# A change to a kernel

A Trainium2 kernel in raw Bass. Each change is traced through the code before it is run; then its result is given, and at the end why.

## The inputs

From the reference program:

~~~python
kernel_name = 'mk_decoder_preln_d2_seqx_r8_9e7971'
~~~

The reference program's inputs, by name, type and shape:

~~~text
x: float32 [4, 512, 128]
ctx_1024: float32 [4, 77, 128]
L0_attn_qkv_w: float32 [128, 384]
L0_attn_qkv_b: float32 [384]
L0_attn_qn_scale: float32 [8]
L0_attn_qn_bias: float32 [8]
L0_attn_kn_scale: float32 [8]
L0_attn_kn_bias: float32 [8]
L0_attn_ttt_gate: float32 [128, 512]
L0_attn_ttt_val: float32 [128, 512]
L0_attn_ttt_proj: float32 [512, 128]
L0_attn_proj_w: float32 [128, 128]
L0_attn_proj_b: float32 [128]
L0_xattn_Wq: float32 [128, 128]
L0_xattn_bq: float32 [128]
L0_xattn_Wk: float32 [128, 128]
L0_xattn_bk: float32 [128]
L0_xattn_Wv: float32 [128, 128]
L0_xattn_bv: float32 [128]
L0_xattn_Wo: float32 [128, 128]
L0_xattn_bo: float32 [128]
L0_ffn_w_up: float32 [512, 128]
L0_ffn_w_down: float32 [128, 512]
L1_attn_Wc: float32 [1280, 128]
L1_attn_bc: float32 [1280]
L1_attn_Wo: float32 [128, 1024]
L1_attn_bo: float32 [128]
L1_xattn_Wq: float32 [128, 512]
L1_xattn_Wkv: float32 [128, 1024]
L1_xattn_Wout: float32 [512, 128]
L1_xattn_gm: float32 [128]
L1_xattn_bm: float32 [128]
L1_xattn_gl: float32 [128]
L1_xattn_bl: float32 [128]
L1_ffn_Wq: float32 [16, 128, 8]
L1_ffn_Wk: float32 [16, 128, 8]
L1_ffn_Wv: float32 [16, 128, 8]
L1_ffn_gate_W: float32 [128, 8]
L1_ffn_W1: float32 [8, 128, 512]
L1_ffn_b1: float32 [8, 512]
L1_ffn_W2: float32 [8, 512, 128]
L1_ffn_b2: float32 [8, 128]
L1_ffn_ln1_g: float32 [128]
L1_ffn_ln1_b: float32 [128]
L1_ffn_ln2_g: float32 [128]
L1_ffn_ln2_b: float32 [128]
~~~

## The kernel

This version passes the check below. Parts that the changes do not touch are left out, as marked.

~~~python
import numpy as np
import concourse.bass as bass
from concourse import mybir
from contextlib import ExitStack
F32 = mybir.dt.float32
BF16 = mybir.dt.bfloat16
F32R = mybir.dt.float32r
U32 = mybir.dt.uint32
ALU = mybir.AluOpType
ACT = mybir.ActivationFunctionType
AX = mybir.AxisListType
BATCH, SEQ, D = 4, 512, 128
P = 128
QT = SEQ // P
TILES = BATCH * QT
CTX = 77
HEADS, HD = 16, 8
PAIRS = 8
GROUPS, LANE = 4, 32
# ... lines 20 to 25 left out
XK = SEQ + CTX
# ... lines 27 to 30 left out
def decoder_kernel(nc, x, ctx_1024, qkv_w, qkv_b, qn_scale, qn_bias, kn_scale, kn_bias, ttt_gate, ttt_val,
# ... lines 32 to 35 left out
    with stack:
        def sb(name, shape, dt=F32):
            return stack.enter_context(nc.sbuf_tensor(name, shape, dt))
        def sem(name):
            return stack.enter_context(nc.semaphore(name))
        X = sb("X", [P, TILES, D])
        ident = sb("ident", [P, P])
        ident_bf = sb("ident_bf", [P, P], BF16)
        causal_bf = sb("causal_bf", [P, P], BF16)
        head_mask = sb("head_mask", [P, HEADS])
# ... lines 46 to 50 left out
        W0T = sb("W0T", [P, 3, D])
        WoA = sb("WoA", [P, GROUPS, D])
        SEL = sb("SEL", [P, GROUPS, D + HEADS])
        upT = sb("upT", [P, HID])
        downT = sb("downT", [P, M, D])
        WcT = sb("WcT", [P, 1280])
        Wo1T = sb("Wo1T", [P, 8, D])
        Wq1 = sb("Wq1", [P, 512])
        Wkv1 = sb("Wkv1", [P, 1024])
        Wout1 = sb("Wout1", [P, 4, D])
        WF = sb("WF", [P, 3, HEADS, HD])
        gateW = sb("gateW", [P, E])
        W1 = sb("W1", [P, E, HID])
        W2 = sb("W2", [P, E, M, D])
        b2r = sb("b2r", [E, D])
# ... lines 66 to 68 left out
        bc = sb("bc", [P, 7, D])
        BV0, BO0, BO1, G1, C1, G2, C2 = range(7)
        BROW = sb("BROW", [P, 1024], F32R)
        CT_all = sb("CT_all", [P, BATCH, CTX])
        CN_all = sb("CN_all", [P, BATCH, CTX])
        with nc.sbuf_tensor("PARTS", [P, 4, SEQ], F32R) as PARTS:
            pass
        PTA = sb("PTA", [P, 7680])
        OTA = sb("OTA", [P, 4096])
# ... lines 78 to 80 left out
        VA = sb("VA", [P, 4096])
        VPA = sb("VPA", [P, 2048])
        QXA = sb("QXA", [P, 2048])
        PB = sb("PB", [P, 2, XK])
        YN = sb("YN", [P, QT, D])
        Y2 = sb("Y2", [P, QT, D])
        YT = sb("YT", [P, SEQ])
        YF = sb("YF", [P, QT, D])
        CT = sb("CT", [P, CTX])
        CN = sb("CN", [P, CTX])
        st = sb("st", [P, QT, 6])
        mv = sb("mv", [P, QT, 2])
        var = sb("var", [P, QT])
        rstd = sb("rstd", [P, QT])
# ... lines 95 to 101 left out
        row_mask = sb("row_mask", [P, 2])
        negmax = sb("negmax", [P, 2, 2, QT])
        maxparts = sb("maxparts", [P, 2, QT, 2, 2], F32R)
        ones_col = sb("ones_col", [P, 1])
# ... lines 106 to 112 stand in the diff
        upraw = QXA[:, 0:512]
        downraw = QXA[:, 512:1024]
        ctxraw = QXA[:, 1024:1536].rearrange("p (b d) -> p b d", b=4)
        ctxn = QXA[:, 1536:2048].rearrange("p (b d) -> p b d", b=4)
        wcraw = PTA[:, 0:1280]
# ... lines 118 to 124 stand in the diff
        proj = KMA[:, 1408:1920].rearrange("p (m d) -> p m d", m=M)
        projT = KMA[:, 1920:2432]
        pw = KMA[:, 2432:2560]
# ... lines 128 to 134 left out
        QTall = OTA[:, 0:2048]
        Kn = PTA[:, 0:2048].rearrange("p (t d) -> p t d", d=D)
        KTall = PTA[:, 2048:4096]
        Vn = PTA[:, 4096:6144].rearrange("p (t d) -> p t d", d=D)
        sg = [VA[:, 0:512], VA[:, 512:1024]]
        t1 = [VA[:, 1024:1536], VA[:, 1536:2048]]
        us = [VA[:, 2048:2560], VA[:, 2560:3072]]
        dg = VA[:, 3072:3584]
        du = VA[:, 3584:4096]
        hh = [OTA[:, 2048:2560], OTA[:, 2560:3072]]
        ww = [OTA[:, 3072:3584], OTA[:, 3584:4096]]
# ... lines 146 to 149 left out
        nx = [PTA[:, 6144 + 512 * i:6656 + 512 * i] for i in range(3)]
        nxT = [VA[:, 512 * i:512 * i + 512] for i in range(3)]
# ... lines 152 to 155 left out
        qkvs = VA[:, 0:1024].rearrange("p (t w d) -> p t w d", t=QT, w=2)
        kraw = VA[:, 1024:1536].rearrange("p (t d) -> p t d", t=QT)
        sq4 = VA[:, 2048:3072]
        fh = VA[:, 0:2048].rearrange("p (m n) -> p m n", m=M)
        foT = VA[:, 2048:2560]
        fsg = VA[:, 2560:3584].rearrange("p (k n) -> p k n", k=2)
# ... lines 162 to 165 left out
        s_x, s_w0, s_wt, s_wr, s_out = (sem(n) for n in ("x_loaded", "raw_loaded", "ttt_loaded", "rest_loaded", "stored"))
        s_const = sem("consts_ready")
        s_pad, s_absum, s_thr, s_tern = (sem(n) for n in ("pads_ready", "abs_sums", "abs_total", "ternary_ready"))
        s_tr, s_ev = sem("prep_transposed"), sem("prep_evacuated")
        class Norm:
            def __init__(self, name):
                self.var, self.rstd, self.done = sem(name + "_var"), sem(name + "_rstd"), sem(name + "_done")
        n_ctx, n_in, n_b = Norm("ctx_ln"), Norm("in_ln"), Norm("batch_ln")
        def ln_vector(dve, norm, n, srcs, dsts, rows=P):
            for j, s in enumerate(srcs):
                nc.vector.bn_stats(st[0:rows, j, :], s)
            dve.drain()
            for j in range(len(srcs)):
                nc.vector.bn_aggr(mv[0:rows, j, :], st[0:rows, j, :])
            dve.drain()
            k = len(srcs)
# ... lines 182 to 190 stand in the diff
                .then_inc(norm.rstd, 1)
        prep = []
        def group(srcs, dst, rows=P, after=None):
            prep.append((srcs, dst, rows, after))
        group([vrow[:, :]], V[:, :], NVEC, None)
        group([w0raw[:, i, :] for i in range(3)], W0T[:, :, :])
# ... lines 197 to 202 left out
        group([ctxraw[0:CTX, b, :] for b in range(BATCH)], CT_all[:, :, :], CTX)
        group([wo0pad[:, j, :, :] for j in range(4)], WoA[:, :, :], P, "pads")
        group([idpad[:, j, :, :] for j in range(4)], SEL[:, :, 0:D], P, "pads")
        group([ctxn[0:CTX, b, :] for b in range(BATCH)], CN_all[:, :, :], CTX, "ctx")
        group([ternq[:, 0, i * P:(i + 1) * P] for i in range(4)], upT[:, :], P, "tern")
        group([ternq[:, 1, i * P:(i + 1) * P] for i in range(4)], downT[:, :, :], P, "tern")
# ... lines 209 to 215 stand in the diff
        s_rowdone = sem("row_done")
        (s_scores, s_max, s_exp, s_norm, s_turned, s_moved, s_values, s_outs) = (
            sem(w) for w in ("scores_ready", "maxima_ready", "exp_ready", "probs_normalised", "probs_turned", "probs_T_ready",
# ... lines 219 to 265 left out
        def attention_vector(dve, b, a, maximum, normalise, copy_out):
# ... lines 267 to 270 left out
            done = 0
            for i in range(U + 1):
# ... lines 273 to 278 left out
                if i == a.group * (done + 1) + 4:
                    out_of(done)
                    done += 1
            for v in range(done, a.groups):
                out_of(v)
        GH = GROUPS
        a0 = Attention(None, 16, 4, 2, lambda k: k // 4 - 1 if k % 4 == 0 and k >= 8 else 0)
        ax = Attention(a0, 32, 8, 1, lambda k: (k // 4 - 3) // 2 + 1 if k % 4 == 0 and k >= 12 else 0)
        (m_parts, m_picked, m_stacked, m_keys, m_scores, m_max, m_split, m_turned, m_rows, m_scoresT, m_exp, m_acc01, m_acc23,
         m_acc, m_sums, m_inv, m_spread, m_norm, m_values, m_outs) = (sem("m_" + w) for w in (
# ... lines 289 to 470 left out
        def paired_vector(dve, b, a, values=None):
# ... lines 472 to 476 left out
            def split_maxima(s):
# ... lines 478 to 481 left out
                Vv.tensor_tensor(maxparts[:, s % 2, :, :, 1], nm, maxparts[:, s % 2, :, :, 0].bitcast(F32), ALU.subtract)                    .then_inc(m_split, 1)
# ... lines 483 to 520 left out
        def paired_pool(pool, b, a):
            g = nc.gpsimd
            def keys(s):
                for e in range(2):
                    rows = slice(LANE * e, LANE * (e + 1))
                    g.tensor_tensor(KRING[rows, (2 * s + e) % 6, :], KSTACK[rows, s, :],
                                    ones_col[rows, 0:1].to_broadcast([LANE, SEQ]), ALU.mult).then_inc(m_keys, 1)
# ... lines 528 to 549 left out
        s_b_k, s_b_v, s_b_q, s_b_ks, s_b_vs, s_b_qs, s_b_km, s_b_o = (sem("x0_" + n) for n in (
            "k", "v", "q", "k_biased", "v_biased", "q_scaled", "k_masked", "out"))
        s_c_u, s_c_g, s_c_r1, s_c_T, s_c_Ts, s_c_o, s_c_x = (sem("ffn_" + n) for n in (
            "up", "gelu", "rms", "turned", "moved", "down", "added"))
        s_d_q, s_d_qb, s_d_v, s_d_vx, s_d_vs, s_d_o = (sem("a1_" + n) for n in (
            "qk", "qk_biased", "v", "v_sloped", "v_ready", "out"))
        s_e_q, s_e_qs, s_e_k, s_e_ks, s_e_v, s_e_vs, s_e_o = (sem("x1_" + n) for n in (
            "q", "q_ready", "k", "k_masked", "v", "v_ready", "out"))
        s_f_q, s_f_qs, s_f_v, s_f_vs, s_f_o, s_f_y, s_f_g, s_f_gs, s_f_d, s_f_e, s_f_c, s_f_cT, s_f_cTs, s_f_b2, s_f_acc0 = (
            sem("f1_" + n) for n in ("qk", "qk_ready", "v", "v_ready", "attn", "y_ready", "gate", "logits",
                                     "top_gap", "top_exp", "combine", "combine_turned", "combine_T", "b2", "acc_started"))
        s_f_h, s_f_hs, s_f_dn, s_f_acc = (sem("moe_" + n) for n in ("hidden", "relu", "down", "added"))
        PSF = PSUM[:, :, :].rearrange("p b n -> p (b n)")
        VP = VPA[:, :].rearrange("p (t h c) -> p t h c", t=QT, h=HEADS)
# ... lines 564 to 567 left out
        KM0 = KMA[:, 0:HEADS * CTX].rearrange("p (h k) -> p h k", h=HEADS)
        KSTACK = OTA[0:64, :].rearrange("p (s k) -> p s k", s=PAIRS)
        acc01 = [QXA[:, 0:1024], PB[:, :, :].rearrange("p r n -> p (r n)")[:, 0:1024]]
# ... lines 571 to 573 left out
        PT0 = PTA[:, 0:4096].rearrange("p (r g q) -> p r g q", r=2, g=4)
        PTe = PTA[:, :].rearrange("p (r k q) -> p r k q", r=3, k=5)
        OT = OTA[:, :].rearrange("p (g q) -> p g q", q=SEQ)
        V1 = VA[:, :].rearrange("p (k n) -> p k n", k=QT)
        VX = VA[:, 0:2560].rearrange("p (k n) -> p k n", k=5)
        HC = VA[:, 0:2048].rearrange("p (t n) -> p t n", t=QT)
        HTC = PTA[:, 0:2048].rearrange("p (t n) -> p t n", t=QT)
        HE = PTA[:, 0:4096].rearrange("p (r m n) -> p r m n", r=2, m=M)
# ... lines 582 to 596 left out
        s_yT, s_yTs = sem("in_transposed"), sem("in_yT_ready")
        s_qkv, s_qkvb, s_ss, s_nrm, s_qk = (sem(n) for n in ("qkv_ready", "qkv_biased", "head_sums", "head_norms", "qk_ready"))
        s_qkT, s_qkTs, s_kn, s_sqr, s_uc = (sem(n) for n in ("qk_transposed", "qkT_stored", "k_stored", "qk_squared", "value_copied"))
        s_gu, s_sig, s_t, s_h, s_w = (sem(n) for n in ("gu_ready", "sigmoid_ready", "silu_ready", "h_ready", "w_ready"))
        s_hT, s_hTs, s_pred, s_dp, s_dpT, s_dpTs, s_dh, s_dgu = (sem(n) for n in (
            "hT_ready", "hT_stored", "pred_ready", "dpred_ready", "dpredT_ready", "dpredT_stored", "dh_ready", "dgu_ready"))
        s_grad, s_gs, s_sq, s_tot, s_tots, s_nrt, s_x0 = (sem(n) for n in (
            "grads_ready", "grads_stored", "square_sums", "square_total", "total_stored", "norm_ready", "x_scaled"))
        s_xt0, s_xt0s = sem("ns_xT_ready"), sem("ns_xT_stored")
        s_A, s_As, s_A2, s_B, s_XN, s_XTN, s_XNs, s_XTNs, s_upd = (sem(n) for n in (
            "ns_A", "ns_A_stored", "ns_A2", "ns_B", "ns_X", "ns_XT", "ns_X_stored", "ns_XT_stored", "weights_updated"))
        s_fg, s_fu, s_fs, s_ft, s_fh, s_fo, s_fos, s_fy, s_fx = (sem(n) for n in (
            "f_gate", "f_val", "f_sigmoid", "f_silu", "f_h", "f_o", "f_oT", "f_y", "f_x"))
        @block.sync
        def _(sp):
            def load(dst, src, s):
                sp.dma_start(dst, src).then_inc(s, 16)
            load(X[:, :, :], x.rearrange("b (t p) d -> p (b t) d", p=P), s_x)
            for i, w in enumerate((x1_gm, x1_bm, x1_gl, x1_bl, x0_bq, x0_bk)):
                load(vrow[i:i + 1, :], w.rearrange("(o d) -> o d", o=1), s_w0)
            load(vrow[6:8, :], a1_bc[0:256].rearrange("(o d) -> o d", o=2), s_w0)
            load(vrow[8:40, :], f1_b1.rearrange("e (m d) -> (e m) d", d=D), s_w0)
            for i, w in enumerate((qn_scale, qn_bias, kn_scale, kn_bias)):
                load(vrow[40 + i:41 + i, :].rearrange("o (h d) -> o h d", d=HD),
                     w.rearrange("(o d) -> o d", o=1).unsqueeze(1).to_broadcast([1, HEADS, HD]), s_w0)
            for i, w in enumerate((x0_Wq, x0_Wk, x0_Wv, x0_Wo)):
                load(w0raw[:, i, :], w, s_w0)
# ... lines 624 to 630 stand in the diff
            load(wqkv, qkv_w, s_wt)
            load(gate, ttt_gate, s_wt)
            load(val, ttt_val, s_wt)
            load(pw, proj_w, s_wt)
            load(bqkv, qkv_b.partition_broadcast(P), s_wt)
            load(bproj, proj_b.partition_broadcast(P), s_wt)
            load(kscale8, kn_scale.partition_broadcast(P), s_wt)
# ... lines 638 to 643 stand in the diff
            for i, w in enumerate((f1_Wq, f1_Wk, f1_Wv)):
                load(WF[:, i, :, :], w.rearrange("h d f -> d h f"), s_wr)
            load(gateW[:, :], f1_gate, s_wr)
            load(b2r[:, :], f1_b2, s_wr)
            load(W1[:, :, :], f1_W1.rearrange("e d f -> d e f"), s_wr)
            load(W2[:, :, :, :].rearrange("p e m d -> p (e m) d"), f1_W2.rearrange("e (m p) d -> p (e m) d", p=P), s_wr)
            with sp.Fori(0, BATCH) as b:
                sp.wait_ge(s_rowdone, b + 1)
# ... lines 652 to 658 stand in the diff
            g.memset(ident[:, :], 0.0)
            g.memset(ones[:, :], 1.0)
            g.memset(head_mask[:, :], 1.0)
# ... lines 662 to 667 left out
            g.memset(scratch, 0.0)
            g.memset(SEL[:, :, D:D + HEADS], 0.0)
            g.memset(row_mask[:, :], 1.0)
            g.iota(iota_i[:, :], pattern=[[1, E]], base=0, channel_multiplier=0)
# ... lines 672 to 677 left out
            g.affine_select(out=ident[:, :], in_=ident[:, :], compare_op=ALU.not_equal, fill=1.0, base=0,
                            pattern=[[-1, P]], channel_multiplier=1)
            g.affine_select(out=head_mask[:, :], in_=head_mask[:, :], compare_op=ALU.is_ge, fill=0.0, base=0,
# ... lines 681 to 686 stand in the diff
                                channel_multiplier=4)
                g.affine_select(out=pk, in_=pk, compare_op=ALU.not_equal, fill=1.0, base=2 + i, pattern=[[-1, 578]],
                                channel_multiplier=4)
# ... lines 690 to 716 stand in the diff
                for t in range(TILES):
                    n, par = step * TILES + t, t % 2
                    pool.wait_ge(s_t, n + 1)
# ... lines 720 to 724 left out
                    g.tensor_tensor(ww[par], ww[par], zz, ALU.subtract)
# ... lines 726 to 728 left out
                pool.wait_ge(s_tots, step + 1)
                g.tensor_tensor(sm[:, 8:11], sm[:, 4:7], pos_half[:, 0:3], ALU.pow).then_inc(s_nrt, 1)
            def next_row(n):
# ... lines 732 to 737 stand in the diff
                ln = iter(range(2, NLN + 2))
                def norm():
                    ln_pool(pool, n_b, b * NLN + next(ln))
                norm()
# ... lines 742 to 744 left out
                norm()
                paired_pool(pool, b, full)
                norm()
                norm()
                norm()
                paired_pool(pool, b, causal)
                norm()
                next_row(b + 1)
                norm()
                norm()
            pool.wait_ge(s_rowdone, BATCH)
        @block.tensor
        def _(pe):
            T = nc.tensor
            pe.wait_ge(s_const, 1)
            pe.wait_ge(s_w0, N_W0)
            pe.wait_ge(s_absum, 1)
            T.matmul(bank(7, 2), ones[:, :], sm[:, 0:2], start=True, stop=True).then_inc(s_thr, 1)
            for i, (srcs, dst, rows, after) in enumerate(prep):
# ... lines 764 to 770 stand in the diff
                    pe.wait_ge(s_ev, i - 6)
                for j, s in enumerate(srcs):
                    last = T.transpose(PSUM[:, i % 7, j * rows:(j + 1) * rows], s, ident[0:rows, 0:rows])
                last.then_inc(s_tr, 1)
# ... lines 775 to 782 stand in the diff
                for j in range(QT):
                    T.matmul(PSUM[:, 1 + j, 0:384], YT[:, j * P:(j + 1) * P], wqkv, start=True, stop=True)\
                        .then_inc(s_qkv, 1)
                for w in range(2):
                    pe.wait_ge(s_qk, c + 1)
                    for j in range(QT):
                        last = T.transpose(PSUM[:, 5 + w, j * P:(j + 1) * P], qkvs[:, j, w, :], ident[:, :])
                    last.then_inc(s_qkT, 1)
            pe.wait_ge(s_qkTs, 2 * BATCH)
            pe.wait_ge(s_kn, BATCH)
            with pe.Fori(0, STEPS) as step:
# ... lines 794 to 801 left out
                for t in range(TILES):
                    n, par = step * TILES + t, t % 2
                    pe.wait_ge(s_h, n + 1)
                    for m in range(M):
                        last = T.transpose(PSUM[:, 2, m * P:(m + 1) * P], hh[par][:, m * P:(m + 1) * P], ident[:, :])
# ... lines 807 to 817 left out
                    T.transpose(PSUM[:, 3, 128:256], dp, ident[:, :]).then_inc(s_dpT, 1)
# ... lines 819 to 824 left out
                for i in range(3):
                    pe.wait_ge(s_x0, step * 3 + i + 1)
                    for m in range(M):
                        last = T.transpose(PSUM[:, 1 + i, m * P:(m + 1) * P], nx[i][:, m * P:(m + 1) * P], ident[:, :])
# ... lines 829 to 852 left out
            with pe.Fori(0, BATCH) as c:
# ... lines 854 to 863 left out
                last.then_inc(s_fo, 1)
                pe.wait_ge(s_fos, c + 1)
                for j in range(QT):
# ... lines 867 to 874 stand in the diff
                pe.wait_ge(s_ctx, n + 1)
# ... lines 876 to 889 stand in the diff
            with pe.Fori(0, BATCH) as b:
                lns = iter(range(2, NLN + 2))
                trs = iter(range(2, NTR + 2))
# ... lines 893 to 901 stand in the diff
                        for k in range(n):
                            last = T.matmul(PSUM[:, dst, j * P:(j + 1) * P], OT[:, k, j * P:(j + 1) * P], weights[:, k, :],
                                            start=(k == 0), stop=(k == n - 1))
                    last.then_inc(s, 1)
                def turn4(k):
                    for c in range(4):
                        last = T.transpose(PSUM[:, 2 + k % 2, c * P:(c + 1) * P], PB[:, k % 2, c * P:(c + 1) * P], ident[:, :])
# ... lines 909 to 911 left out
                def score(i):
                    j, t = i // 4, i % 4
                    return T.matmul(bank(i % 2, 4 * CTX), QS[:, t * P:(t + 1) * P], KM0[:, 4 * j:4 * j + 4, :],
                                    start=True, stop=True)
                def turn(k):
                    for g in range(GH):
                        last = T.transpose(PSUM[0:CTX, 2 + k % 2, g * P:(g + 1) * P], PB[:, k % 2, g * CTX:(g + 1) * CTX],
                                           ident[:, :])
                    return last
                def value(v):
                    for g in range(GH):
                        last = T.matmul(PSUM[g * LANE:(g + 1) * LANE, 4 + v % 2, :], VP[0:CTX, 0, 4 * v + g, :],
                                        PT0[0:CTX, v % 2, g, :], start=True, stop=True)
# ... lines 925 to 927 left out
                project(6, GROUPS, WoA, s_b_o)
                turn_rows(YN)
                for t in range(QT):
                    T.matmul(bank(t), YT[:, t * P:(t + 1) * P], upT[:, :], start=True, stop=True).then_inc(s_c_u, 1)
                for t in range(QT):
# ... lines 933 to 935 left out
                    for m in range(M):
                        last = T.transpose(PSUM[:, 4 + t % 2, m * P:(m + 1) * P], HC[:, t, m * P:(m + 1) * P], ident[:, :])
# ... lines 938 to 944 left out
                turn_rows(YN)
                T.matmul(bank(1), WcT[:, P:2 * P], YT[:, :], start=True, stop=True).then_inc(s_d_q, 1)
                T.matmul(bank(0), WcT[:, 0:P], YT[:, :], start=True, stop=True).then_inc(s_d_q, 1)
                def project_values(n):
# ... lines 949 to 952 left out
                    T.matmul(bank(6 + n % 2), KRING[96:128, 0, 0:P], BROW[96:128, 512 * (n % 2):512 * (n % 2 + 1)],
# ... lines 954 to 1007 left out
                def value(v):
                    for c in range(5):
                        rows = P if c < 4 else CTX
# ... lines 1011 to 1049 left out
                pe.wait_ge(s_f_y, b + 1)
# ... lines 1051 to 1092 left out
        def _(act):
# ... lines 1094 to 1108 left out
            with act.Fori(0, BATCH) as c:
# ... lines 1110 to 1112 left out
                A.activation(sq4, VA[:, 0:1024], ACT.Square).then_inc(s_sqr, 1)
# ... lines 1114 to 1161 left out
            def context_keys(n):
                act.wait_ge(s_b_k, n + 1)
                A.activation(KT0[:, 0:CTX], bank(7, CTX), ACT.Identity, bias=V[:, BK0:BK0 + 1]).then_inc(s_b_ks, 1)
            def first_queries(n):
# ... lines 1166 to 1168 left out
                A.activation(QS, bank(6), ACT.Identity, scale=HD ** -0.5, bias=vs[:, 0:1]).then_inc(s_b_qs, 1)
            context_keys(0)
            first_queries(0)
            with act.Fori(0, BATCH) as b:
                trs = iter(range(2, NTR + 2))
                def rows_T(scale=None, bias=None):
                    act.wait_ge(s_bT, b * NTR + next(trs))
# ... lines 1176 to 1207 left out
                A.activation(Qraw, bank(0), ACT.Identity, scale=HD ** -0.5, bias=vs[:, 1:2]).then_inc(s_d_qb, 1)
# ... lines 1209 to 1217 left out
                for c in range(5):
                    rows = P if c < 4 else CTX
                    act.wait_ge(s_e_v, b * 5 + c + 1)
                    A.activation(VX[0:rows, c, :], PSUM[0:rows, c, :], ACT.Copy).then_inc(s_e_vs, 1)
                def move(k):
                    h, t = k // 4, k % 4
                    A.activation(PTe[0:CTX, h % 3, 4, t * P:(t + 1) * P], PSUM[0:CTX, 7, 0:P], ACT.Copy)
# ... lines 1225 to 1231 left out
                A.activation(Qraw, bank(0), ACT.Copy, scale=D ** -0.5).then_inc(s_f_qs, 1)
# ... lines 1233 to 1252 left out
            act.wait_ge(s_rowdone, BATCH)
        @block.vector
        def _(dve):
            Vv = nc.vector
            def head_groups(ap):
                return ap.rearrange("p t w (h d) -> p (t w h) d", d=HD)
            dve.wait_ge(s_w0, N_W0)
# ... lines 1260 to 1262 left out
            Vv.tensor_scalar(sm[:, 2:4], bank(7, 2), 0.5 / (HID * D), None, ALU.mult)
# ... lines 1264 to 1266 left out
            for i, w in enumerate((upraw, downraw)):
                Vv.tensor_scalar(tern[:, i, :], w, sm[:, 2 + i:3 + i], None, ALU.is_gt)
                dve.drain()
                Vv.scalar_tensor_tensor(tern[:, i, :], w, sm[:, 4 + i:5 + i], tern[:, i, :], ALU.is_lt, ALU.subtract)
                dve.drain()
                Vv.scalar_tensor_tensor(tern[:, i, :], tern[:, i, :], -1.0, w, ALU.mult, ALU.subtract)
                dve.drain()
                last = Vv.tensor_tensor(ternq[:, i, :], tern[:, i, :], w, ALU.add)
# ... lines 1275 to 1289 stand in the diff
            for dst, src in ((kscale, kscale8), (kbias, kbias8)):
                Vv.tensor_copy(dst.rearrange("p (h d) -> p h d", d=HD), src.unsqueeze(1).to_broadcast([P, HEADS, HD]))
            with dve.Fori(0, BATCH) as c:
                ln_vector(dve, n_in, c + 1, [X[:, bass.ds(c * QT + j, 1), :].rearrange("p o d -> p (o d)") for j in range(QT)],
                          [YN[:, j, :] for j in range(QT)])
# ... lines 1295 to 1301 left out
                Vv.tensor_reduce(normw[:, 0:128], sq4.rearrange("p (g d) -> p g d", d=HD), AX.X, ALU.add).then_inc(s_ss, 1)
# ... lines 1303 to 1307 left out
                g3 = VA[:, 0:1024].rearrange("p (g d) -> p g d", d=HD)
                Vv.tensor_tensor(g3, g3, normw[:, 0:128].unsqueeze(2).to_broadcast([P, P, HD]), ALU.mult).then_inc(s_qk, 1)
                dve.drain()
                Vv.tensor_tensor(kraw, qkvs[:, :, 1, :], kscale.unsqueeze(1).to_broadcast([P, QT, D]), ALU.mult)
                dve.drain()
                Vv.tensor_tensor(Kn[:, bass.ds(c * QT, QT), :], kraw, kbias.unsqueeze(1).to_broadcast([P, QT, D]), ALU.add)\
                    .then_inc(s_kn, 1)
                dve.wait_ge(s_qkTs, 2 * c + 2)
            with dve.Fori(0, STEPS) as step:
# ... lines 1317 to 1327 left out
                for t in range(TILES):
# ... lines 1329 to 1332 left out
                    Vv.tensor_tensor(dp, bank(3, P), Vn[:, t, :], ALU.subtract)
                    dve.drain()
                    Vv.tensor_scalar(dp, dp, 2.0 / (TILES * P * D), None, ALU.mult).then_inc(s_dp, 1)
# ... lines 1336 to 1370 left out
            with dve.Fori(0, BATCH) as c:
# ... lines 1372 to 1379 left out
                xs = X[:, bass.ds(c * QT, QT), :]
# ... lines 1381 to 1383 left out
                Vv.tensor_tensor(xs, xs, Y2[:, :, :], ALU.add).then_inc(s_fx, 1)
            Vv.memset(VPA[:, :], 0.0)
            dve.drain()
            Vv.memset(VP[:, :, :, HD:HD + 1], 1.0).then_inc(s_zero, 1)
            dve.wait_ge(s_wr, N_WR)
            dve.drain()
            def context_values(n):
                dve.wait_ge(s_b_v, n + 1)
                Vv.tensor_tensor(VP[0:CTX, 0, :, 0:HD], PSUM[0:CTX, 6, 0:P].rearrange("p (h d) -> p h d", d=HD),
                                 bc[0:CTX, BV0, :].rearrange("p (h d) -> p h d", d=HD), ALU.add).then_inc(s_b_vs, 1)
            def context_masked(n):
                dve.wait_ge(s_b_ks, n + 1)
                Vv.tensor_tensor(KM0, KT0[:, 0:CTX].unsqueeze(1).to_broadcast([P, HEADS, CTX]),
                                 head_mask[:, :].unsqueeze(2).to_broadcast([P, HEADS, CTX]), ALU.mult).then_inc(s_b_km, 1)
# ... lines 1398 to 1405 left out
            with dve.Fori(0, BATCH) as b:
                lns = iter(range(2, NLN + 2))
                xs = X[:, bass.ds(b * QT, QT), :]
# ... lines 1409 to 1412 left out
                def norm(src, dst):
                    dve.drain()
                    ln_vector(dve, n_b, b * NLN + next(lns), src, dst)
                def rows(i):
                    return bc[:, i, :].unsqueeze(1).to_broadcast([P, QT, D])
# ... lines 1418 to 1438 left out
                def normalise(k):
                    Vv.reciprocal(rinv[:, k % 2, :], rsum[:, k % 2, :])
                    dve.drain()
                    p3 = PB[:, k % 2, 0:4 * CTX].rearrange("p (g k) -> p g k", g=4)
                    return Vv.tensor_tensor(p3, p3, rinv[:, k % 2, :].unsqueeze(2).to_broadcast([P, 4, CTX]), ALU.mult)
                attention_vector(dve, b, a0, maximum, normalise, lambda v: Vv.tensor_copy(OT[:, v, :], bank(4 + v % 2)))
                dve.wait_ge(s_b_o, b + 1)
                Vv.tensor_tensor(Y2[:, :, :], tok(6), rows(BO0), ALU.add)
                dve.drain()
                Vv.tensor_tensor(xs, xs, Y2[:, :, :], ALU.add)
                norm([xt(j) for j in range(QT)], tiles(YN))
                dve.drain()
                for j in range(QT):
                    last = Vv.tensor_tensor_reduce(out=KMA[:, j * P:(j + 1) * P], in0=YN[:, j, :], in1=YN[:, j, :], scale=1.0,
# ... lines 1453 to 1455 left out
                Vv.tensor_scalar(root[:, 0, :], root[:, 0, :], float(D) ** -0.5, 1e-8, ALU.mult, ALU.add)
# ... lines 1457 to 1471 left out
                norm([xt(j) for j in range(QT)], tiles(YN))
# ... lines 1473 to 1482 left out
                Vv.tensor_tensor(xs, xs, YN[:, :, :], ALU.add)
                dve.wait_ge(s_d_o, b + 1)
                Vv.tensor_tensor(Y2[:, :, :], PSUM[:, 2:6, 0:D], rows(BO1), ALU.add)
                dve.drain()
                Vv.scalar_tensor_tensor(Y2[:, :, :], Y2[:, :, :], SLOPE, Y2[:, :, :], ALU.mult, ALU.max)
                dve.drain()
                Vv.tensor_tensor(xs, xs, Y2[:, :, :], ALU.add)
                norm([xt(j) for j in range(QT)], tiles(YN))
                norm(tiles(YN), tiles(Y2))
# ... lines 1492 to 1500 left out
                Vv.tensor_tensor(xs, tok(7), xs, ALU.add)
                norm([xt(j) for j in range(QT)], tiles(YN))
                for i, raw in ((1, Kraw), (0, Qraw)):
                    dve.wait_ge(s_f_qs, 2 * b + 2 - i)
                    split(i, raw)
                dve.wait_ge(s_f_v, b + 1)
# ... lines 1507 to 1512 stand in the diff
                for j in range(QT):
                    Vv.tensor_tensor(Y2[:, j, :].rearrange("p (h d) -> p h d", d=HD), bank(2 + j, D).rearrange("p (h d) -> p h d", d=HD),
                                     rsums[:, j, :].unsqueeze(2).to_broadcast([P, HEADS, HD]), ALU.mult)
                norm(tiles(Y2), tiles(Y2))
# ... lines 1517 to 1525 stand in the diff
                for j in range(QT):
                    Vv.max(top[:, j, :], logit[:, j, :])
                dve.drain()
                for j in range(QT):
                    Vv.max_index(topi[:, j, :], top[:, j, :], logit[:, j, :])
                Vv.tensor_tensor(tw[:, 0, :], top[:, :, 1], top[:, :, 0], ALU.subtract).then_inc(s_f_d, 1)
# ... lines 1532 to 1546 left out
                Vv.tensor_copy(Y2[:, :, :], tok(6))
                for e in range(E):
                    dve.drain()
                    dve.wait_ge(s_f_dn, b * E + e + 1)
                    for j in range(QT):
                        last = Vv.scalar_tensor_tensor(Y2[:, j, :], PSUM[:, 4 + e % 2, j * P:(j + 1) * P], comb[:, j, e:e + 1],
                                                       Y2[:, j, :], ALU.mult, ALU.add)
                    last.then_inc(s_f_acc, 1)
# ... lines 1555 to 1560 stand in the diff
                norm(tiles(Y2), tiles(Y2))
# ... lines 1562 to 1572 stand in the diff
        "L0_xattn_Wo", "L0_xattn_bo", "L0_ffn_w_up", "L0_ffn_w_down", "L1_attn_Wc", "L1_attn_bc", "L1_attn_Wo",
        "L1_attn_bo", "L1_xattn_Wq", "L1_xattn_Wkv", "L1_xattn_Wout", "L1_xattn_gm", "L1_xattn_bm", "L1_xattn_gl",
        "L1_xattn_bl", "L1_ffn_Wq", "L1_ffn_Wk", "L1_ffn_Wv", "L1_ffn_gate_W", "L1_ffn_W1", "L1_ffn_b1",
        "L1_ffn_W2", "L1_ffn_b2", "L1_ffn_ln1_g", "L1_ffn_ln1_b", "L1_ffn_ln2_g", "L1_ffn_ln2_b"]
def kernel(**inputs):
# ... lines 1578 to 1587 left out
    out = nc.dram_tensor("out_dram", (BATCH, SEQ, D), F32, kind="ExternalOutput").ap()
# ... lines 1589 to 1591 left out
~~~

## The check

Each version is built for the chip and then run in the instruction-level simulator with its race detector on. The run must end, and the outputs must be finite and agree with the reference within bounds. A version can fail by a data race, a semaphore race, a deadlock, NaN or inf, wrong values, a read of memory that it has not written, or a refusal by the build. The simulator fills memory that was never written with NaN and refuses most reads of bytes that still belong to an earlier tile.

## Change 1, to the kernel above

~~~diff
--- before.py
+++ after.py
@@ -106,7 +106,7 @@
         rsums = sb("rsums", [P, QT, HEADS])
         ones = YF[:, 0, :]
         vrow = Y2[0:NVEC, 0, :]
-        scratch = VA[:, 0:1155]
+        scratch = OTA[:, 2048:3203]
         w0raw = VPA[:, 0:512].rearrange("p (w d) -> p w d", w=4)
         wo0pad = VPA[:, 512:1024].rearrange("p (j g c) -> p j g c", j=4, g=4)
         idpad = VPA[:, 1024:1536].rearrange("p (j g c) -> p j g c", j=4, g=4)
@@ -118,7 +118,7 @@
         wo1raw = PTA[:, 1280:2304]
         tern = PTA[:, 2304:3328].rearrange("p (w n) -> p w n", w=2)
         ternq = PTA[:, 3328:4352].rearrange("p (w n) -> p w n", w=2)
-        biasraw = PTA[:, 4352:5376]
+        biasraw = PB[:, :, :].rearrange("p r n -> p (r n)")[:, 0:1024]
         wqkv = KMA[:, 0:384]
         gate = KMA[:, 384:896]
         val = KMA[:, 896:1408]
@@ -182,9 +182,8 @@
             nc.vector.tensor_scalar(var[0:rows, 0:k], mv[0:rows, 0:k, 1], LN_EPS, None, ALU.add).then_inc(norm.var, 1)
             dve.wait_ge(norm.rstd, n)
             for j, (s, d) in enumerate(zip(srcs, dsts)):
-                last = nc.vector.tensor_scalar(d, s, mv[0:rows, j, 0:1], rstd[0:rows, j:j + 1],
-                                               ALU.subtract, ALU.mult)
-            last.then_inc(norm.done, 1)
+                nc.vector.tensor_scalar(d, s, mv[0:rows, j, 0:1], rstd[0:rows, j:j + 1], ALU.subtract, ALU.mult)\
+                    .then_inc(norm.done, 1)
         def ln_pool(pool, norm, n, rows=P, k=QT):
             pool.wait_ge(norm.var, n)
             nc.gpsimd.tensor_tensor(rstd[0:rows, 0:k], var[0:rows, 0:k], neg_half[0:rows, 0:k], ALU.pow)\
@@ -209,7 +208,7 @@
         NPREP = len(prep)
         NLN = 8
         NTR = 6
-        s_zero = sem("value_pads_zero")
+        s_zero, s_brow = sem("value_pads_zero"), sem("value_bias_ready")
         s_ctx = sem("context_row_ready")
         s_bT, s_bTs = sem("rows_transposed"), sem("rows_T_ready")
         s_pow, s_powd = sem("square_sums_ready"), sem("roots_ready")
@@ -624,7 +623,6 @@
             load(proj, ttt_proj.rearrange("(m p) d -> p m d", p=P), s_w0)
             load(wcraw.rearrange("p (t d) -> p t d", d=D), a1_Wc.rearrange("(t p) d -> p t d", p=P), s_w0)
             load(wo1raw, a1_Wo, s_w0)
-            load(biasraw[96:128, :], a1_bc[256:1280].partition_broadcast(32), s_w0)
             load(ctxraw[0:CTX, :, :], ctx_1024.rearrange("b s d -> s b d"), s_w0)
             load(upraw.rearrange("p (t d) -> p t d", d=D), w_up.rearrange("(t p) d -> p t d", p=P), s_w0)
             load(downraw, w_down, s_w0)
@@ -638,6 +636,7 @@
             load(kbias8, kn_bias.partition_broadcast(P), s_wt)
             for i, w in enumerate((x0_bv, x0_bo, a1_bo, f1_g1, f1_c1, f1_g2, f1_c2)):
                 load(bc[:, i, :], w.partition_broadcast(P), s_wr)
+            load(biasraw[96:128, :], a1_bc[256:1280].partition_broadcast(32), s_wr)
             load(Wq1[:, :], x1_Wq, s_wr)
             load(Wkv1[:, :], x1_Wkv, s_wr)
             load(Wout1[:, :, :], x1_Wout.rearrange("(m p) d -> p m d", p=P), s_wr)
@@ -652,7 +651,7 @@
                 sp.dma_start(out[bass.ds(b, 1), :, :].rearrange("o (t p) d -> p (o t) d", p=P),
                              X[:, bass.ds(b * QT, QT), :]).then_inc(s_out, 16)
             sp.wait_ge(s_out, 16 * BATCH)
-        N_W0, N_WT, N_WR = 16 * 23, 16 * 8, 16 * 17
+        N_W0, N_WT, N_WR = 16 * 22, 16 * 8, 16 * 18
         @block.gpsimd
         def _(pool):
             g = nc.gpsimd
@@ -681,6 +680,25 @@
                             pattern=[[-HD, HEADS]], channel_multiplier=1)
             g.affine_select(out=causal_bf[:, :], in_=causal_bf[:, :], compare_op=ALU.is_ge, fill=MASKED, base=0,
                             pattern=[[-1, P]], channel_multiplier=1)
+            g.affine_select(out=SEL[:, :, D:D + HEADS], in_=SEL[:, :, D:D + HEADS], compare_op=ALU.not_equal, fill=1.0, base=-HD,
+                            pattern=[[P, GROUPS], [-LANE, HEADS]], channel_multiplier=1)
+            g.affine_select(out=row_mask[:, :], in_=row_mask[:, :], compare_op=ALU.is_ge, fill=0.0, base=-96,
+                            pattern=[[-2, 2]], channel_multiplier=1)
+            pool.drain()
+            g.affine_select(out=row_mask[:, :], in_=row_mask[:, :], compare_op=ALU.is_ge, fill=0.0, base=97,
+                            pattern=[[2, 2]], channel_multiplier=-1)
+            pool.drain()
+            g.affine_select(out=head_mask[:, :], in_=head_mask[:, :], compare_op=ALU.is_ge, fill=0.0, base=HD - 1,
+                            pattern=[[HD, HEADS]], channel_multiplier=-1)
+            g.tensor_copy(ident_bf[:, :], ident[:, :])
+            g.tensor_scalar(idpad[:, :, :, 0:HD], ident[:, :].rearrange("p (j g c) -> p j g c", j=4, g=4),
+                            1.0, None, ALU.mult).then_inc(s_const, 1)
+            pool.drain()
+            pool.wait_ge(s_w0, N_W0)
+            g.tensor_copy(wo0pad[:, :, :, 0:HD], w0raw[:, 3, :].rearrange("p (j g c) -> p j g c", j=4, g=4))\
+                .then_inc(s_pad, 1)
+            ln_pool(pool, n_ctx, 1, CTX)
+            pool.drain()
             pq, pk = scratch[:, 0:577], scratch[:, 577:1155]
             for i in range(2):
                 g.affine_select(out=pq, in_=pq, compare_op=ALU.not_equal, fill=1.0, base=1 + 2 * i, pattern=[[-1, 577]],
@@ -690,27 +708,9 @@
                 pool.drain()
             g.tensor_copy(PICKQ[:, :], pq)
             g.tensor_copy(PICKK[:, :], pk)
-            g.affine_select(out=SEL[:, :, D:D + HEADS], in_=SEL[:, :, D:D + HEADS], compare_op=ALU.not_equal, fill=1.0, base=-HD,
-                            pattern=[[P, GROUPS], [-LANE, HEADS]], channel_multiplier=1)
-            g.affine_select(out=row_mask[:, :], in_=row_mask[:, :], compare_op=ALU.is_ge, fill=0.0, base=-96,
-                            pattern=[[-2, 2]], channel_multiplier=1)
-            pool.drain()
-            g.affine_select(out=row_mask[:, :], in_=row_mask[:, :], compare_op=ALU.is_ge, fill=0.0, base=97,
-                            pattern=[[2, 2]], channel_multiplier=-1)
-            pool.drain()
             for i in range(6):
                 g.tensor_copy(KRING[:, i, :], row_mask[:, i % 2:i % 2 + 1].to_broadcast([P, SEQ]))
             pool.drain()
-            g.affine_select(out=head_mask[:, :], in_=head_mask[:, :], compare_op=ALU.is_ge, fill=0.0, base=HD - 1,
-                            pattern=[[HD, HEADS]], channel_multiplier=-1)
-            g.tensor_copy(ident_bf[:, :], ident[:, :])
-            g.tensor_scalar(idpad[:, :, :, 0:HD], ident[:, :].rearrange("p (j g c) -> p j g c", j=4, g=4),
-                            1.0, None, ALU.mult).then_inc(s_const, 1)
-            pool.wait_ge(s_const, 1)
-            pool.wait_ge(s_w0, N_W0)
-            g.tensor_copy(wo0pad[:, :, :, 0:HD], w0raw[:, 3, :].rearrange("p (j g c) -> p j g c", j=4, g=4))\
-                .then_inc(s_pad, 1)
-            ln_pool(pool, n_ctx, 1, CTX)
             with pool.Fori(0, BATCH) as c:
                 ln_pool(pool, n_in, c + 1)
             with pool.Fori(0, STEPS) as step:
@@ -732,6 +732,18 @@
                 row = n % BATCH
                 g.tensor_copy(CT[:, :], CT_all[:, bass.ds(row, 1), :].rearrange("p o s -> p (o s)"))
                 g.tensor_copy(CN[:, :], CN_all[:, bass.ds(row, 1), :].rearrange("p o s -> p (o s)")).then_inc(s_ctx, 1)
+            tail = slice(96, 128)
+            pool.drain()
+            pool.wait_ge(s_wr, N_WR)
+            g.tensor_copy(BROW[tail, :], biasraw[tail, :])
+            pool.drain()
+            g.tensor_tensor(biasraw[tail, :], biasraw[tail, :], BROW[tail, :].bitcast(F32), ALU.subtract)
+            pool.drain()
+            g.tensor_tensor(biasraw[tail, :], biasraw[tail, :], ident[tail, 97:98].to_broadcast([32, 1024]), ALU.mult)
+            g.tensor_tensor(BROW[tail, :], BROW[tail, :].bitcast(F32), ident[tail, 96:97].to_broadcast([32, 1024]), ALU.mult)
+            pool.drain()
+            g.tensor_tensor(BROW[tail, :], BROW[tail, :].bitcast(F32), biasraw[tail, :], ALU.add).then_inc(s_brow, 1)
+            pool.drain()
             next_row(0)
             ln_pool(pool, n_b, 1)
             with pool.Fori(0, BATCH) as b:
@@ -764,7 +776,7 @@
                 if after == "pads":
                     pe.wait_ge(s_pad, 1)
                 if after == "ctx":
-                    pe.wait_ge(n_ctx.done, 1)
+                    pe.wait_ge(n_ctx.done, BATCH)
                 if after == "tern":
                     pe.wait_ge(s_tern, 1)
                 if i >= 7:
@@ -775,8 +787,8 @@
             pe.wait_ge(s_ev, NPREP)
             pe.wait_ge(s_wt, N_WT)
             with pe.Fori(0, BATCH) as c:
-                pe.wait_ge(n_in.done, c + 1)
                 for j in range(QT):
+                    pe.wait_ge(n_in.done, c * QT + j + 1)
                     last = T.transpose(PSUM[:, 0, j * P:(j + 1) * P], YN[:, j, :], ident[:, :])
                 last.then_inc(s_yT, 1)
                 pe.wait_ge(s_yTs, c + 1)
@@ -867,8 +879,10 @@
                     last = T.matmul(PSUM[:, 5, j * P:(j + 1) * P], foT[:, j * P:(j + 1) * P], pw, start=True, stop=True)
                 last.then_inc(s_fy, 1)
                 pe.wait_ge(s_fx, c + 1)
-            def turn_tiles(src):
+            def turn_tiles(src, norm=None):
                 for j in range(QT):
+                    if norm is not None:
+                        pe.wait_ge(n_b.done, QT * (norm - 1) + (j + 1))
                     last = T.transpose(PSUM[:, 7, j * P:(j + 1) * P], src[:, j, :], ident[:, :])
                 last.then_inc(s_bT, 1)
             def project_context(n):
@@ -876,14 +890,14 @@
                 T.matmul(bank(7, CTX), W0T[:, 1, :], CT[:, :], start=True, stop=True).then_inc(s_b_k, 1)
                 T.matmul(PSUM[0:CTX, 6, 0:P], CT[:, :], W0T[:, 2, :], start=True, stop=True).then_inc(s_b_v, 1)
             def turn_first(n, norm):
-                pe.wait_ge(n_b.done, norm)
                 pe.wait_ge(s_b_ks, n + 1)
                 pe.wait_ge(s_b_vs, n + 1)
-                turn_tiles(YN)
+                turn_tiles(YN, norm)
             def project_queries(n):
                 pe.wait_ge(s_bTs, n * NTR + 1)
                 T.matmul(bank(6), W0T[:, 0, :], YT[:, :], start=True, stop=True).then_inc(s_b_q, 1)
             pe.wait_ge(s_zero, 1)
+            pe.wait_ge(s_brow, 1)
             project_context(0)
             turn_first(0, 1)
             project_queries(0)
@@ -893,9 +907,8 @@
                 def turn_rows(src, norm_done=True, extra=0):
                     for _ in range(extra):
                         next(lns)
-                    if norm_done:
-                        pe.wait_ge(n_b.done, b * NLN + next(lns))
-                    turn_tiles(src)
+                    norm = b * NLN + next(lns)
+                    turn_tiles(src, norm if norm_done else None)
                     pe.wait_ge(s_bTs, b * NTR + next(trs))
                 def project(dst, n, weights, s):
                     for j in range(QT):
@@ -1275,15 +1288,6 @@
             last.then_inc(s_tern, 1)
             ln_vector(dve, n_ctx, 1, [ctxraw[0:CTX, b, :] for b in range(BATCH)],
                       [ctxn[0:CTX, b, :] for b in range(BATCH)], CTX)
-            tail = slice(96, 128)
-            Vv.tensor_copy(BROW[tail, :], biasraw[tail, :])
-            dve.drain()
-            Vv.tensor_tensor(biasraw[tail, :], biasraw[tail, :], BROW[tail, :].bitcast(F32), ALU.subtract)
-            dve.drain()
-            Vv.tensor_scalar(biasraw[tail, :], biasraw[tail, :], ident[tail, 97:98], None, ALU.mult)
-            dve.drain()
-            Vv.scalar_tensor_tensor(BROW[tail, :], BROW[tail, :].bitcast(F32), ident[tail, 96:97], biasraw[tail, :],
-                                    ALU.mult, ALU.add)
             dve.wait_ge(s_wt, N_WT)
             dve.wait_ge(s_x, 16)
             dve.wait_ge(s_ev, NPREP)
@@ -1507,6 +1511,7 @@
                 Vv.tensor_copy(VP[:, :, :, 0:HD].rearrange("p t h d -> p (t h) d"),
                                bank(6).rearrange("p (g d) -> p g d", d=HD)).then_inc(s_f_vs, 1)
                 paired_vector(dve, b, causal)
+                Vv.tensor_tensor(YF[:, :, :], YN[:, :, :], rows(C1), ALU.add)
                 dve.wait_ge(s_f_o, b + 1)
                 Vv.reciprocal(rsums[:, :, :], PSUM[:, 2:6, D:D + HEADS])
                 dve.drain()
@@ -1517,9 +1522,7 @@
                 dve.drain()
                 Vv.tensor_tensor(Y2[:, :, :], Y2[:, :, :], rows(G1), ALU.mult)
                 dve.drain()
-                Vv.tensor_tensor(Y2[:, :, :], Y2[:, :, :], rows(C1), ALU.add)
-                dve.drain()
-                Vv.tensor_tensor(YF[:, :, :], Y2[:, :, :], YN[:, :, :], ALU.add).then_inc(s_f_y, 1)
+                Vv.tensor_tensor(YF[:, :, :], Y2[:, :, :], YF[:, :, :], ALU.add).then_inc(s_f_y, 1)
                 dve.wait_ge(s_f_g, b + 1)
                 Vv.tensor_copy(logit[:, :, :], bank(6, QT * E).rearrange("p (t e) -> p t e", e=E))
                 dve.drain()
@@ -1555,6 +1558,11 @@
                     if e == 1:
                         dve.drain()
                         first_norm(b + 1, b * NLN + next(lns))
+                    if e == 2:
+                        dve.drain()
+                        Vv.tensor_tensor(xs, xs, YF[:, :, :], ALU.add)
+                    if e == 3:
+                        Vv.tensor_tensor(xs, xs, rows(C2), ALU.add)
                     if e == 5:
                         context_values(b + 1)
                         context_masked(b + 1)
@@ -1562,11 +1570,7 @@
                 dve.drain()
                 Vv.tensor_tensor(Y2[:, :, :], Y2[:, :, :], rows(G2), ALU.mult)
                 dve.drain()
-                Vv.tensor_tensor(Y2[:, :, :], Y2[:, :, :], rows(C2), ALU.add)
-                dve.drain()
-                Vv.tensor_tensor(YF[:, :, :], YF[:, :, :], Y2[:, :, :], ALU.add)
-                dve.drain()
-                Vv.tensor_tensor(xs, xs, YF[:, :, :], ALU.add).then_inc(s_rowdone, 1)
+                Vv.tensor_tensor(xs, xs, Y2[:, :, :], ALU.add).then_inc(s_rowdone, 1)
 _INS = ["x", "ctx_1024", "L0_attn_qkv_w", "L0_attn_qkv_b", "L0_attn_qn_scale", "L0_attn_qn_bias", "L0_attn_kn_scale",
         "L0_attn_kn_bias", "L0_attn_ttt_gate", "L0_attn_ttt_val", "L0_attn_ttt_proj", "L0_attn_proj_w",
         "L0_attn_proj_b", "L0_xattn_Wq", "L0_xattn_bq", "L0_xattn_Wk", "L0_xattn_bk", "L0_xattn_Wv", "L0_xattn_bv",
~~~

### Trace

1. Hunks in order.
- H1: `scratch` moves from `VA[:, 0:1155]` to `OTA[:, 2048:3203]`.
- H2: `biasraw` moves from `PTA` to the first 1024 columns of `PB`.
- H3: `ln_vector` increments `norm.done` once per tile instead of once per call.
- H4: new semaphore `s_brow`.
- H5, H6: the `biasraw` load moves from `s_w0` to `s_wr`.
- H7: `N_W0` 16*22, `N_WR` 16*18.
- H8, H9: Pool setup reordered; `s_const`, `s_pad` and `ln_pool(n_ctx)` now precede the `pq`/`pk`, `PICKQ`/`PICKK` and `KRING` work.
- H10: the `BROW` computation on Pool, ending in `s_brow`.
- H11, H12: PE waits `n_ctx.done >= BATCH` and `n_in.done >= c*QT+j+1`.
- H13 to H15: per-tile `n_b.done` waits in `turn_tiles`, `pe.wait_ge(s_brow, 1)`, `next(lns)` moved out of `if norm_done`.
- H16: the DVE `BROW` block removed.
- H17, H18: `YF = YN + C1` early, then `YF = Y2 + YF`.
- H19, H20: `xs += YF` at e == 2, `xs += C2` at e == 3, final `xs += Y2`.

2. Load counts (H5 to H7). One load leaves `s_w0` (23 to 22). On `s_wr`: 7 `bc` rows, `biasraw`, `Wq1`, `Wkv1`, `Wout1`, 3 `WF`, `gateW`, `b2r`, `W1`, `W2` = 18. Both constants match.

3. `n_ctx.done` and `n_in.done` (H3, H11, H12). The context norm has 4 sources, so the count ends at 4 = BATCH. For `n_in`, trip c adds 4: PE waits 1..4 at c=0, 9..12 at c=2, 13..16 at c=3, and tile j's own write supplies value c*4+j+1. All increments come from DVE, whose queue is strict FIFO by the Trainium skill, PSUM — Partial Sum Buffer.

4. `n_b.done` (H13). Every `norm` call increments, with 4 tiles each, so norm k covers values 4(k-1)+1..4k. `turn_first(0, 1)` waits 1..4. At b=0 the norms 2..9 cover 5..36; at b=3, norm 33 ends at 132. `b * NLN + next(lns)` is a loop expression, and `QT * (norm - 1) + (j + 1)` is the same kind of arithmetic as `b * E + e + 1` elsewhere. The waits for `s_b_ks` and `s_b_vs` still precede the bank 7 writes.

5. Does H15 shift the norm index? Before, a call with `norm_done=False` consumed no index; now it consumes one. `lns` holds 8 values. DVE has eight norms per trip: YN after `s_b_o`, YN before `s_d_o`, YN and YN-to-Y2 after it, YN after `tok(7)`, Y2-to-Y2 in the f1 block, `first_norm`, the last Y2-to-Y2. The printed calls are `turn_rows(YN)` twice, both with the default. `YF` is not a norm output, and `pe.wait_ge(s_f_y, b + 1)` guards its use on PE. If that turn passes `norm_done=False`, it follows norm 7: `next(lns)` now takes 7 without a wait, where earlier nothing was taken. A later draw for `turn_first` would then get one index higher. The call sites are left out, so no shift is shown by the printed lines.

6. `scratch` in `OTA[:, 2048:3203]` (H1). 3203 < 4096. `g.memset(scratch, 0.0)` still writes it first, and Pool drains lie between. The range overlaps `hh` (2048:3072) and `ww[0]` (3072:3584), not `QTall` (0:2048). The last reads are the `PICKQ`/`PICKK` copies, followed by `pool.drain()` after the `KRING` loop and before the `n_in` loop. Other engines reach `hh`/`ww` only after waits that descend from `n_in.rstd`, which Pool raises after that drain. The work now runs later, near the `VA` users. Closed by that drain.

7. Pool reorder (H8, H9). What did `s_const` cover that it no longer covers? `PICKQ`, `PICKK`, `KRING`. Their PE readers come after `pe.wait_ge(s_brow, 1)` and `n_in.done`, both downstream of the drain. The two `row_mask` selects keep a drain between them, and two more drains precede the `KRING` copies. The second `head_mask` select and the `ident` reads follow two drains after the first writes. The removed `pool.wait_ge(s_const, 1)` is replaced by `pool.drain()`, which orders `idpad` before `s_pad`.

8. `biasraw` in `PB` (H2, H10). `PB` holds 2*589 = 1178 columns, so 0:1024 fits. The DMA writes partitions 96:128 at the start; Pool reads after `pool.wait_ge(s_wr, N_WR)`. Do earlier phases use `PB`? The printed names over it are `acc01[1]` and the probabilities, all in the batch loop. Those writes depend on PE scores, which follow `pe.wait_ge(s_brow, 1)`; that increment sits on the last reader of `biasraw`.

9. Order inside H10. Copy, drain, subtract, drain, two multiplies, drain, add. The two undrained multiplies touch `biasraw` and `BROW` separately and share only reads of `ident`. Values: partition 96 keeps the rounded part, 97 the remainder, the rest zero, as in the removed fused op. Multiplying by 1 or 0 loses nothing. `BROW` rows 96:128 are written before PE's read at `project_values`.

10. Legality on Pool. All operands are SBUF and start at partition 96. F32R outputs from GpSimd `tensor_copy` and `tensor_tensor` are the open question. `KRING` feeds the same matmul as `BROW`, so it is of the same four-byte class, and Pool writes it by `tensor_copy` and by `tensor_tensor` with a broadcast second operand. Its declared dtype is left out, and the Trainium skill does not say whether GpSimd may write float32r.

11. Removed DVE block (H16). It held three drains and no waits. Next come waits for `s_wt`, `s_x`, `s_ev >= NPREP`, and copies into `kscale`/`kbias`. `s_ev` at NPREP descends from PE's `n_ctx.done` wait, so the context norm's reads of `mv` and `rstd` finish before the next norm overwrites them.

12. H17. `YF = YN + C1` reads `YN` from the norm after `tok(7)`; DVE waited on `s_f_qs`, downstream of all four tile increments. The earlier `YF` readers: `ones` in the first phases, and in trip b-1 `YF = Y2 + YF`, PE's turn and `xs += YF`, all behind many waits and drains. Then drains lie before `YF = Y2 + YF`. The sum is Y2*G1 + (YN + C1), the same terms.

13. H19, H20. At e == 2 a drain precedes `xs += YF`. At e == 3 the loop-head `dve.drain()` separates it from `xs += C2`. `first_norm(b + 1)` at e == 1 reads the next rows of `X`; at b=3 it may wrap to row 0, read only. `YF` is unchanged through the expert loop in the printed lines: `Y2` starts from `tok(6)`, and the last norm is Y2-to-Y2, so `xs` is no input to it. The final add follows a drain and carries `s_rowdone`. Total: xs + YF + C2 + Y2*G2, as before. If E < 4 the adds would vanish, but `e == 5` shows E >= 6.

14. Weighing. No printed line shows a fault. The riskiest new access is PE's read of `BROW` and the reuse of `PB` after Pool's block, closed by `pe.wait_ge(s_brow, 1)`. Open risks: an index shift from H15, which would show as a deadlock, a build error or a race on `YN`, and a refusal of the F32R writes on Pool. The forecast is a pass.

Verdict before the run: it passes the check (chance of passing: 62 in 100).

### Result

The version passed the check.

## Why change 1 passed

A near version failed with a data race:

~~~text
RaceCondition: Serialization hazard (Pool instruction with Q7 core 6 reading SBUF partitions 96-111 then Pool instruction with Q7 core 0 reading SBUF partitions 96-111): the earlier instruction is Pool instruction #178 and engine Pool is only synchronized with Pool instructions through #177 when the current instruction issues; two Q7 cores both reading, or both writing, the same 16 SBUF partitions at the same time can corrupt data and hang the Pool engine (seen on trn2 hardware). Make the Pool engine wait for the earlier instruction's completion before it issues the current one.
Earlier instruction:
[cut]
~~~

From that version to this one:

~~~diff
--- before.py
+++ after.py
@@ -734,4 +734,5 @@
                 g.tensor_copy(CN[:, :], CN_all[:, bass.ds(row, 1), :].rearrange("p o s -> p (o s)")).then_inc(s_ctx, 1)
             tail = slice(96, 128)
+            pool.drain()
             pool.wait_ge(s_wr, N_WR)
             g.tensor_copy(BROW[tail, :], biasraw[tail, :])
~~~

The riskiest place is the entry to the new Pool block. `g.tensor_copy(BROW[tail, :], biasraw[tail, :])` has operands that start at partition 96. In a Pool compute instruction the Q7 cores are counted from the operand's start partition, so core 0 serves partitions 96-111. The last printed Pool instruction before it, `g.tensor_tensor(sm[:, 8:11], sm[:, 4:7], pos_half[:, 0:3], ALU.pow)`, starts at partition 0, so there core 6 serves partitions 96-111 (16*6 = 96).

The deciding rule comes from the message: two Q7 cores must not both read, or both write, the same 16 partitions at once. Different tensors do not help. The Trainium skill, GPSIMD Engine Reference, states that consecutive Pool instructions are no barrier between cores.

`pool.wait_ge(s_wr, N_WR)` counts DMA loads only and does not wait for Pool's own work. The `pool.drain()` before it does, and that line is the only difference from the near version. The message names core 6 in instruction #178, then core 0, with Pool synchronized only through #177. The pair is likely the `pow` and this copy, since the earlier instruction is cut. The closing `pool.drain()` separates the block from `next_row(0)`, whose copies start at partition 0. In the kernel before the change the block ran on DVE. The chip: not run.

The trace in hindsight. The pass was reached without the deciding reason. Step 9 begins its list at "Copy, drain, subtract" and omits the `pool.drain()` ahead of the copy. Step 10 notes that the operands "start at partition 96" but checks legality only. Step 14 names `pe.wait_ge(s_brow, 1)` as closing the riskiest access; the near version also had that wait and still raced.

Step 14 ranks the risk wrongly: the near version raced at the entry to the Pool block, not at PE's read of `BROW` or the reuse of `PB`. Step 7 undercounts: five drains, not two, run between the second `row_mask` select and the `KRING` copies; its conclusion stands. Step 5 rested on left-out call sites, and step 10 inferred `KRING`'s dtype, whose declaration is left out, from the matmul it shares with `BROW`. Steps 8 and 12 relied on left-out uses of `PB` and `YF`.

The result settles both open doubts for the check: moving `next(lns)` caused no deadlock, refusal or race, and the build accepted float32r writes on Pool.

To carry over. When a block on a partition slice such as `slice(96, 128)` moves to GpSimd, check for a `pool.drain()` or a wait on Pool's own completion wherever neighbouring Pool instructions differ in start partition and both read, or both write, the same 16 partitions, at the block's entry and at its exit. A wait on a DMA semaphore does not by itself order the Q7 cores, and the hazard holds even when the tensors differ.
